# A change to a kernel

A Trainium2 kernel in raw Bass. Each change is traced through the code before it is run; then its result is given, and at the end why.

## The inputs

From the reference program:

~~~python
kernel_name = 'mk_adaln_attn_ffn_d1_seqx_r8_2be867'
~~~

The reference program's inputs, by name, type and shape:

~~~text
x: float32 [128, 32, 256]
itok_B_0_7: int32 [128]
fside_8xS_0: float32 [8, 32]
itok_B_0_6: int32 [128]
L0_cond_weights: float32 [8, 32, 32]
L0_attn_Wq: float32 [256, 256]
L0_attn_bq: float32 [256]
L0_attn_Wk: float32 [256, 256]
L0_attn_bk: float32 [256]
L0_attn_Wv: float32 [256, 256]
L0_attn_bv: float32 [256]
L0_attn_Wo: float32 [256, 256]
L0_attn_bo: float32 [256]
L0_cond2_W: float32 [256, 256]
L0_cond2_A: float32 [8, 16, 256]
L0_cond2_Bm: float32 [8, 256, 16]
L0_cond2_scalings: float32 [8]
L0_ffn_w_gate: float32 [32, 256]
L0_ffn_wg: float32 [32, 256, 128]
L0_ffn_wu: float32 [32, 256, 128]
L0_ffn_wd: float32 [32, 128, 256]
L0_ffn_sg: float32 [256, 256]
L0_ffn_su: float32 [256, 256]
L0_ffn_sd: float32 [256, 256]
~~~

## The kernel

This version passes the check below. Parts that the changes do not touch are left out, as marked.

~~~python
from contextlib import ExitStack
import numpy as np
import concourse.bass as bass
import concourse.mybir as mybir
F32 = mybir.dt.float32
BF16 = mybir.dt.bfloat16
I32 = mybir.dt.int32
U32 = mybir.dt.uint32
ALU = mybir.AluOpType
ACT = mybir.ActivationFunctionType
AX = mybir.AxisListType.X
P = 128
E = 256
S = 32
B = 128
NB = P // S
T = B * S
TILES = T // P
H = 16
D = E // H
KC = E // P
HC = H // KC
XB = 4
SUBJ = 8
RANK = P // 8
MASKED = -1.0e30
NX = 32
F = 128
G = 8
TOP_GROUPS = 3
TOP_K = 6
FC = 2
SLOT_TILES = -(-((T * TOP_K - NX) // P + NX) // 8) * 8
ROWS = T + P
HXW = E + NX
NI = TILES + 1
DCW = P + 2
NDC = -(-NX // 3)
# ... lines 39 to 53 left out
def build(nc, x, subj, fside, adapter, wcond, wq, bq, wk, bk, wv, bv, wo, bo, w2, at, scal, bm,
          alibi, headmask, quadmask, acol, ident, wg,
          wgu, wd, sg, su, sd, tri, tail2, tailr, iotas, ecols, pcol, out):
    with ExitStack() as ctx:
        def sb(name, shape, dt=F32):
            return ctx.enter_context(nc.sbuf_tensor(name, shape, dt))
        def pb(name, shape, dt=F32):
            return ctx.enter_context(nc.psum_tensor(name, shape, dt))
        def sem(name):
            return ctx.enter_context(nc.semaphore(name))
        wsel_dram = nc.dram_tensor("wsel", (B, S * S), F32, kind="Internal").ap()
        bsel_dram = nc.dram_tensor("bsel", (B, S), F32, kind="Internal").ap()
        htab = nc.dram_tensor("htab", (ROWS, HXW), F32, kind="Internal").ap()
        acc = [nc.dram_tensor(f"acc{i}", (ROWS, E), F32, kind="Internal").ap() for i in range(2)]
        wgu_sb = sb("wgu_sb", [P, KC, NX, 2 * F])
        wd_sb = sb("wd_sb", [P, NX, E])
# ... lines 70 to 73 left out
        id_sb = sb("id_sb", [P, P])
        zrow = sb("zrow", [P, HXW])
        phase_a = ExitStack()
        def sb(name, shape, dt=F32):
            return phase_a.enter_context(nc.sbuf_tensor(name, shape, dt))
        def pb(name, shape, dt=F32):
            return phase_a.enter_context(nc.psum_tensor(name, shape, dt))
# ... lines 81 to 130 left out
        def sb(name, shape, dt=F32):
            return ctx.enter_context(nc.sbuf_tensor(name, shape, dt))
        tri_sb = sb("tri_sb", [P, 2, DCW], BF16)
        tail2_sb = sb("tail2_sb", [2, NI], BF16)
        tailr_sb = sb("tailr_sb", [2, DCW], BF16)
        io_sb = sb("io_sb", [NI, 2, SLOT_TILES])
        ec_sb = sb("ec_sb", [NX, 4 * NX + 2])
        pcol_sb = sb("pcol_sb", [P, 1])
        one_b = sb("one_b", [P, 2], BF16)
        dc = sb("dc", [NI, NX, DCW], BF16)
        pr_tab = sb("pr_tab", [NI, SLOT_TILES])
        r0_tab = sb("r0_tab", [P, SLOT_TILES])
        e_tab = sb("e_tab", [1, SLOT_TILES], I32)
        ssil = sb("ssil", [P, FC * P])
        sact = sb("sact", [P, FC * P])
        routing = ExitStack()
        def sb(name, shape, dt=F32):
            return routing.enter_context(nc.sbuf_tensor(name, shape, dt))
# ... lines 149 to 160 left out
        nti = sb("nti", [NX, 2], I32)
        ntf = sb("ntf", [NX, 4])
        e1 = sb("e1", [NX, SLOT_TILES])
        e2 = sb("e2", [NX, SLOT_TILES])
        r0e = sb("r0e", [NX, SLOT_TILES])
        ea = sb("ea", [NX, SLOT_TILES])
        routing.close()
        experts = ExitStack()
        def sb(name, shape, dt=F32):
            return experts.enter_context(nc.sbuf_tensor(name, shape, dt))
        step_sb = sb("step_sb", [NI, 2, P], BF16)
        cnt = sb("cnt", [P, 2])
        cmp = sb("cmp", [P, P])
        idx = sb("idx", [P, 8], U32)
        hx = sb("hx", [P, 8, HXW])
        xa = sb("xa", [P, 2, E + F])
        sidx = sb("sidx", [P, 8], U32)
        sil = sb("sil", [P, 2, F])
        act_x = sb("act_x", [P, 2, F])
        y = sb("y", [P, 4, E])
        iop = sb("iop", [NI, P])
        experts.close()
        fa, fb = wgu_sb[:, 0, :, :], wgu_sb[:, 1, :, :]
        h_flat = hT[:, :, :, :].rearrange("p i c n -> p (i c n)")
        def pb(name, shape, dt=F32):
            return psum_s.enter_context(nc.psum_tensor(name, shape, dt))
        psum_s = ExitStack()
        ps_gu = [pb(f"ps_gu{i}", [P, 512]) for i in range(2)]
        ps_x = [pb(f"ps_x{i}", [P, 512]) for i in range(2)]
        ps_y = [pb(f"ps_y{i}", [P, 512]) for i in range(2)]
        ps_i = pb("ps_i", [P, 256])
        ps_sh = pb("ps_sh", [P, 4 * P])
        early_banks = [ps_sh, ps_y[0], ps_y[1], ps_x[1]]
        ps_r = ps_gu + ps_x
        psum_s.close()
        ld_q, ld_o = sem("ld_q"), sem("ld_o")
        ld_idx, ld_x, ld_w, ld_m = sem("ld_idx"), [sem(f"ld_x{i}") for i in range(XB)], sem("ld_w"), sem("ld_m")
# ... lines 198 to 216 left out
                             "tb_done", "e_ready", "tabs_done", "tabs_ready"))
        steps_begun = sem("steps_begun")
        ztrash, trashed = sem("ztrash"), sem("trashed")
        ld_s = sem("ld_s")
        ld_e = sem("ld_e")
        sgu_done, ssil_ready, sact_ready, sd_done, so_ready = (
            sem(n) for n in ("sgu_done", "ssil_ready", "sact_ready", "sd_done", "so_ready"))
        step_ready, i_done, cmp_ready, idx_ready, sidx_ready, xa_done, xa_ready, gu_done, sil_ready, act_ready, dn_done, y_ready = (
            sem(n) for n in ("step_ready", "i_done", "cmp_ready", "idx_ready", "sidx_ready", "xa_done", "xa_ready", "gu_done",
                             "sil_ready", "act_ready", "dn_done", "y_ready"))
        hx_loaded = [sem(f"hx_loaded{i}") for i in range(8)]
        added = [sem(f"added{i}") for i in range(2)]
        ld_f = [sem(f"ld_f{i}") for i in range(8)]
        f_ready, f_stored = sem("f_ready"), sem("f_stored")
        STEPS, HEAD, TAIL = TILES + 3, 4, 3
        NLW, NLO, NLM = 3, 4, 10
        def live(s, off):
            return 0 <= s - off < TILES
        XSTEPS, XUNROLL, XHEAD, XTAIL = SLOT_TILES + 8, 16, 16, 8
        EARLY = TILES - SLOT_TILES // 8
        FCH = 8
        FR = TILES // FCH
        def shared_now(v, s):
            u = s % 8
            return (v - u + 8 * EARLY, u) if s - u < SLOT_TILES else (None, None)
        def phase_a_over(eng):
            eng.wait_ge(g_ready, TILES)
            eng.wait_ge(hT_kept, TILES)
            for b in range(2):
                eng.wait_ge(x1_stored[b], 16 * TILES // 2)
                eng.wait_ge(h_stored[b], 16 * TILES // 2)
        def alive(s, off):
            return 0 <= s - off < SLOT_TILES
        def experts_window(eng, v, s):
            window = ()
            for at, n, there in ((v - 8, 8, s >= 8), (v, XUNROLL, s < SLOT_TILES)):
                if there:
                    _, values = nc.values_load_multi_w_load_instructions(
                        e_tab[0:1, bass.ds(at, n)], engines=[eng.engine], min_val=0, max_val=NX - 1,
                        skip_runtime_bounds_check_because="a one-hot over the experts makes them")
                    window += tuple(values)
                else:
                    window += (None,) * n
            return window
        block = ctx.enter_context(nc.Block())
        @block.sync
        def _(sp):
# ... lines 264 to 279 left out
            sp.dma_start(htab[T:ROWS, :], zrow[:, :]).then_inc(trashed, 16)
            for a_ in acc:
                sp.dma_start(a_[T:ROWS, :], zrow[:, 0:E]).then_inc(trashed, 16)
            assert NX == TILES
            def stores(v, s):
                if live(s, 0):
                    sp.dma_start(wgu_sb[:, :, bass.ds(v, 1), :], wgu.rearrange("(c p) e n -> p c e n", p=P)[:, :, bass.ds(v, 1), :]).then_inc(ld_e, 16)
                    sp.dma_start(wd_sb[:, bass.ds(v, 1), :], wd.rearrange("e p n -> p e n")[:, bass.ds(v, 1), :]).then_inc(ld_e, 16)
                    sp.dma_start(acc[1][bass.ds(v * P, P), :], zrow[:, 0:E]).then_inc(trashed, 16)
                if s == XB - 1:
                    for w_, d_ in ((sg_sb, sg), (su_sb, su), (sd_sb, sd)):
                        sp.dma_start(w_[:, :, :], d_.rearrange("(c p) n -> p c n", p=P)).then_inc(ld_s, 16)
                if live(s, 2):
                    t, b = v - 2, (s - 2) % 2
                    sp.wait_ge(x1_ready, t + 1)
                    sp.dma_start(acc[0][bass.ds(t * P, P), :], x1[:, b, :]).then_inc(x1_stored[b], 16)
                    if live(s, 2 - XB):
                        n = (s - 2) % XB
                        sp.dma_start(xr[:, n, :], x[bass.ds((t + XB) * P, P), :]).then_inc(ld_x[n], 16)
                        sp.dma_start(cb[:, n, :], bias_by_token[bass.ds((t + XB) * P, P)].partition_broadcast(P)).then_inc(ld_cb[n], 16)
                if live(s, 2):
                    t, b = v - 2, (s - 2) % 2
                    sp.wait_ge(h_ready, t + 1)
                    sp.dma_start(htab[bass.ds(t * P, P), 0:E], hrow[:, b, :]).then_inc(h_stored[b], 16)
            run_steps(sp, STEPS, HEAD, TAIL + XB, XB, stores)
            phase_a_over(sp)
            for t_, d_ in ((tri_sb, tri), (tail2_sb, tail2), (tailr_sb, tailr), (io_sb, iotas), (ec_sb, ecols),
                           (pcol_sb, pcol)):
                sp.dma_start(t_[tuple(slice(None) for _ in t_.shape)], d_).then_inc(ld_c, 16)
            def store_weights():
                sp.wait_ge(w_ready, 1)
                sp.dma_start(htab[0:T, E:HXW].rearrange("(i p) e -> p i e", p=P), rt[:, :, :]).then_inc(w_stored, 16)
            store_weights()
            for p_ in range(2):
                sp.wait_ge(added[p_], 16 * SLOT_TILES // 2)
            rows = [a_[0:T, :].rearrange("(i p) e -> p i e", p=P) for a_ in (*acc, out)]
            for k in range(FCH):
                i_ = slice(k * FR, (k + 1) * FR)
                sp.dma_start(fa[:, i_, :], rows[0][:, i_, :]).then_inc(ld_f[k], 16)
                sp.dma_start(fb[:, i_, :], rows[1][:, i_, :]).then_inc(ld_f[k], 16)
            for k in range(FCH):
                i_ = slice(k * FR, (k + 1) * FR)
                sp.wait_ge(f_ready, 2 * k + 2)
                sp.dma_start(rows[2][:, i_, :], fa[:, i_, :]).then_inc(f_stored, 16)
            sp.wait_ge(f_stored, 16 * FCH)
        @block.gpsimd
        def _(pool):
            pool.wait_ge(ld_idx, 16)
            pool.indirect_dma_start(wsel[:, :], None, wcond, bass.IndirectOffsetOnAxis(subj_sb[:, 0:1], 0)).then_inc(got_w, 16)
            pool.indirect_dma_start(bsel[:, :], None, fside, bass.IndirectOffsetOnAxis(subj_sb[:, 0:1], 0)).then_inc(got_b, 16)
            pool.memset(vp[:, :, :, :, :, :], 0.0).then_inc(zeroed, 1)
            pool.memset(pbd[:, :, :], 0.0).then_inc(zeroed, 1)
# ... lines 332 to 334 left out
            def make_wbd(t, n):
                pool.tensor_tensor(wbd[:, n, :, :], wrow[:, bass.ds(t, 1), :].broadcast_to([P, NB, S]),
                                   qmask_sb[:, :, None].broadcast_to([P, NB, S]), ALU.mult).then_inc(wbd_ready, 1)
            make_wbd(0, 0)
            def steps(v, s):
                if live(s, 0):
                    t = v
                    pool.wait_ge(c_done, t + 1)
                    if s == 0:
                        pool.wait_ge(ld_m, 16 * NLM)
                    pool.tensor_tensor(xr[:, s % XB, :], xr[:, s % XB, :], bo_sb[:, :], ALU.add).then_inc(xbo_ready, 1)
                    if live(s, -1):
                        make_wbd(t + 1, (s + 1) % 2)
# ... lines 348 to 356 left out
                            hmask_sb[:, None, :, None].broadcast_to([P, NB, HC, S]), ALU.mult).then_inc(kbd_ready, 1)
                if live(s, 3):
                    t = v - 3
                    pool.wait_ge(hT_ready, t + 1)
                    pool.tensor_copy(hT[:, bass.ds(t, 1), :, :], hTs[:, (s - 3) % 2, None, :, :]).then_inc(hT_kept, 1)
            run_steps(pool, STEPS, HEAD, TAIL + XB, XB, steps)
            phase_a_over(pool)
            pool.memset(gs[:, :, :], -1.0).then_inc(rfill, 1)
            pool.memset(ts[:, :, :], -1.0).then_inc(rfill, 1)
            pool.memset(selb[:, :, :], 0.0).then_inc(rfill, 1)
            pool.memset(one_b[:, :], 1.0).then_inc(rfill, 1)
            def experts_dma(v, s):
                if alive(s, 1):
                    t = v - 1
                    pool.wait_ge(idx_ready, t + 1)
                    if s - 1 >= 8:
                        pool.wait_ge(act_ready, t - 7)
                        pool.wait_ge(xa_done, t - 7)
                if alive(s, 8):
                    t, p_ = v - 8, (s - 8) % 2
                    pool.wait_ge(y_ready, t + 1)
                    pool.wait_ge(sidx_ready, t + 1)
                    if s - 8 >= 2:
                        pool.wait_ge(added[p_], (t - p_) * 8)
                pool.sem_inc(steps_begun, 1)
                if alive(s, 8):
                    t, p_ = v - 8, (s - 8) % 2
                    pool.wait_ge(trashed, 48 + 16 * TILES)
                    pool.indirect_dma_start(acc[p_], bass.IndirectOffsetOnAxis(sidx[:, (s - 8) % 8:(s - 8) % 8 + 1], 0),
                                            y[:, (s - 8) % 4, :], None, compute_op=ALU.add).then_inc(added[p_], 16)
                if alive(s, 1):
                    pool.wait_ge(w_stored, 16)
                    pool.indirect_dma_start(hx[:, (s - 1) % 8, :], None, htab,
                                            bass.IndirectOffsetOnAxis(idx[:, (s - 1) % 8:(s - 1) % 8 + 1], 0)).then_inc(hx_loaded[(s - 1) % 8], 16)
            run_steps(pool, XSTEPS, XHEAD, XTAIL, XUNROLL, experts_dma)
        @block.scalar
        def _(act):
            act.dma_start(qmask_sb[:, :], quadmask).then_inc(ld_q, 16)
            act.dma_start(hmask_sb[:, :], headmask).then_inc(ld_q, 16)
            act.wait_ge(got_w, 16)
            act.dma_start(wsel_dram, wsel[:, :]).then_inc(put_w, 16)
            act.wait_ge(got_b, 16)
            act.dma_start(bsel_dram, bsel[:, :]).then_inc(put_b, 16)
            for t_, d in ((bq_sb, bq), (bk_sb, bk), (bv_sb, bv)):
                act.dma_start(t_[:, :], d).then_inc(ld_m, 16)
            act.dma_start(bo_sb[:, :], bo.partition_broadcast(P)).then_inc(ld_m, 16)
            act.dma_start(alibi_sb[:, :, :], alibi).then_inc(ld_m, 16)
            act.dma_start(adp_i[:, :], adapter.partition_broadcast(P)).then_inc(ld_m, 16)
            act.dma_start(scal_sb[:, :], scal).then_inc(ld_m, 16)
            act.dma_start(acol_sb[:, :], acol).then_inc(ld_m, 16)
            act.dma_start(id_sb[:, :], ident).then_inc(ld_m, 16)
            act.dma_start(wg_sb[:, :, :], wg.rearrange("(c p) n -> p c n", p=P)).then_inc(ld_m, 16)
            act.wait_ge(ld_m, 16 * NLM)
            act.wait_ge(zeroed, 2)
            def steps(v, s):
# ... lines 412 to 425 left out
                if live(s, 3):
                    t = v - 3
                    act.wait_ge(ht_done, t + 1)
                    if s - 3 >= 2:
                        act.wait_ge(g_done, t - 1)
                        act.wait_ge(hT_kept, t - 1)
                    act.activation(hTs[:, (s - 3) % 2, :, :], ps_t[:, :, :], ACT.Copy).then_inc(hT_ready, 1)
                if live(s, 0):
                    t = v
# ... lines 435 to 445 left out
                if live(s, 2):
                    t = v - 2
                    act.wait_ge(x1t_done, t + 1)
                    if s - 2 >= 1:
                        act.wait_ge(h_done, t)
                    act.activation(x1T[:, :, :], ps_t[:, :, :], ACT.Copy).then_inc(x1T_ready, 1)
                if live(s, 0):
                    t = v
# ... lines 454 to 456 left out
                    for a in range(2):
                        ins = act.activation(vp[:, s % 2, :, a, a, :], ps_cv[:, :, :].rearrange("p c (n a d) -> p (c n) a d", a=2, d=D)[:, :, a, :], ACT.Copy)
                    ins.then_inc(v_ready, 1)
                if live(s, 3):
                    t, q = v - 3, (s - 3) % 4
                    act.wait_ge(g_done, t + 1)
                    act.activation(lgT[q * 32:(q + 1) * 32, bass.ds((t - q) * 32, P)], ps_o[q * 32:(q + 1) * 32, 0:P], ACT.Copy).then_inc(g_ready, 1)
                if live(s, 2):
                    t, b = v - 2, (s - 2) % 2
                    act.wait_ge(h_done, t + 1)
                    if s - 2 >= 2:
                        act.wait_ge(h_stored[b], (t - b) * 8)
                        act.wait_ge(ht_done, t - 1)
                    act.activation(hrow[:, b, :], ps_w[:, :], ACT.Copy).then_inc(h_ready, 1)
            run_steps(act, STEPS, HEAD, TAIL, XB, steps)
            phase_a_over(act)
            act.wait_ge(lsh_ready, 2)
            act.activation(rt[:, :, :], rt[:, :, :], ACT.Exp).then_inc(lex_ready, 1)
            def shared_silu(n8, ps=ps_sh):
                act.wait_ge(sgu_done, n8 + 8)
                if not isinstance(n8, int) or n8 > 0:
                    act.wait_ge(sact_ready, n8)
                act.activation(ssil[:, :], ps[:, 0:FC * P], ACT.Silu).then_inc(ssil_ready, 8)
            def shared_out(n8, ps=ps_sh):
                act.wait_ge(sd_done, n8 + 8)
                act.activation(h_flat[:, bass.ds(n8 * (E // 8), E)], ps[:, 0:E], ACT.Copy).then_inc(so_ready, 8)
            for n in range(EARLY):
                shared_silu(8 * n, early_banks[n])
                if n >= 1:
                    shared_out(8 * (n - 1), early_banks[n - 1])
            shared_out(8 * (EARLY - 1), early_banks[EARLY - 1])
            for n in range(NDC):
                e_ = range(3 * n, min(3 * n + 3, NX))
                act.wait_ge(dc_done, n + 1)
                act.activation(dc[:, e_[0]:e_[-1] + 1, :], ps_r[n % 4][0:NI, 0:len(e_) * DCW].rearrange("p (e n) -> p e n", n=DCW), ACT.Copy).then_inc(dc_read, 1)
            def experts_act(v, s):
                if alive(s, 5):
                    t, b = v - 5, (s - 5) % 2
                    act.wait_ge(gu_done, t + 1)
                    if s - 5 >= 2:
                        act.wait_ge(act_ready, t - 1)
                    act.activation(sil[:, b, :], ps_gu[b][:, 0:F], ACT.Silu).then_inc(sil_ready, 1)
                if alive(s, 4) or alive(s, 6):
                    b = (s - 4) % 2
                    part = slice(0 if alive(s, 4) else E, E + F if alive(s, 6) else E)
                    act.wait_ge(xa_done, v - 3)
                    if s >= 6:
                        act.wait_ge(gu_done, v - 5)
                    if s >= 8:
                        act.wait_ge(dn_done, v - 7)
                    act.activation(xa[:, b, part], ps_x[b][:, part], ACT.Copy).then_inc(xa_ready, 1)
                if alive(s, 7):
                    t = v - 7
                    act.wait_ge(dn_done, t + 1)
                    if s - 7 >= 4:
                        p_ = (s - 7) % 2
                        act.wait_ge(added[p_], (t - p_ - 2) * 8)
                    act.activation(y[:, (s - 7) % 4, :], ps_y[(s - 7) % 2][:, 0:E], ACT.Copy).then_inc(y_ready, 1)
                n8, stage = shared_now(v, s)
                if stage == 4:
                    shared_silu(n8)
                if stage == 7:
                    shared_out(n8)
            run_steps(act, XSTEPS, XHEAD, XTAIL, XUNROLL, experts_act)
        @block.vector
        def _(dve):
            dve.wait_ge(ld_m, 16 * NLM)
            dve.tensor_copy(adp_f[:, :], adp_i[:, :]).then_inc(adp_ready, 1)
            dve.wait_ge(adp_ready, 1)
            dve.tensor_scalar(lmask[:, :], adp_f[:, :], acol_sb[:, 0:1], scal_sb[:, 0:1], ALU.is_equal, ALU.mult).then_inc(lmask_ready, 1)
            dve.wait_ge(lmask_ready, 1)
            def steps(v, s):
                if live(s, 1):
                    t = v - 1
                    dve.wait_ge(s_done, t + 1)
                    dve.scalar_tensor_tensor(sc[:, :, :].rearrange("p h k -> p (h k)"), ps_s[:, :], float(D) ** -0.5,
                                             alibi_sb[:, :, :].rearrange("p h k -> p (h k)"), ALU.mult, ALU.add).then_inc(sc_ready, 1)
                    dve.wait_ge(sc_ready, t + 1)
                    dve.tensor_reduce(mx[:, :], sc[:, :, :], AX, ALU.max).then_inc(mx_ready, 1)
# ... lines 536 to 539 left out
                if live(s, 0):
# ... lines 541 to 545 left out
                    dve.tensor_tensor(cT[:, :, :], ps_cv[:, :, :],
                                      cb[:, s % XB, None, :].broadcast_to([P, KC, P]), ALU.add).then_inc(cT_ready, 1)
                if live(s, 1):
                    t = v - 1
                    dve.wait_ge(ex_ready, t + 1)
                    dve.tensor_reduce(sm[:, :], ex[:, :, :], AX, ALU.add).then_inc(sm_ready, 1)
                    dve.wait_ge(sm_ready, t + 1)
                    dve.reciprocal(rs[:, :], sm[:, :]).then_inc(rs_ready, 1)
                if live(s, 2):
# ... lines 555 to 557 left out
                    if s - 2 >= 2:
                        dve.wait_ge(x1_stored[b], (t - b) * 8)
                        dve.wait_ge(x1t_done, t - 1)
                    dve.tensor_tensor(x1[:, b, :], ps_w[:, :], xr[:, (s - 2) % XB, :], ALU.add).then_inc(x1_ready, 1)
                if live(s, 1):
                    t = v - 1
# ... lines 564 to 570 left out
                    for j in range(NB - 1):
                        q = slice(j * S, (j + 1) * S)
                        dve.transpose(pbd[q, :, q], pr[q, :, :])
                if live(s, 2):
# ... lines 575 to 578 left out
                    dve.tensor_tensor(xam[:, :].rearrange("p (j k) -> p j k", j=NB), ps_a[:, :].rearrange("p (j k) -> p j k", j=NB),
                                      lmask[:, bass.ds(t * NB, NB), None].broadcast_to([P, NB, S]), ALU.mult).then_inc(xam_ready, 1)
                if live(s, 1):
                    q = slice((NB - 1) * S, P)
                    dve.transpose(pbd[q, :, q], pr[q, :, :]).then_inc(pbd_ready, 1)
            run_steps(dve, STEPS, HEAD, TAIL, XB, steps)
            def shared_mult(n8, ps=ps_sh):
                dve.wait_ge(ssil_ready, n8 + 8)
                if not isinstance(n8, int) or n8 > 0:
                    dve.wait_ge(sd_done, n8)
                dve.tensor_tensor(sact[:, :], ssil[:, :], ps[:, FC * P:2 * FC * P], ALU.mult).then_inc(sact_ready, 8)
            assert EARLY == 4
            phase_a_over(dve)
            HT = TILES // 2
# ... lines 593 to 599 left out
            dve.wait_ge(lex_ready, 1)
            dve.tensor_reduce(lsum[:, :], rt[:, :, :], AX, ALU.add).then_inc(rdve, 1)
            dve.wait_ge(rdve, 3)
            dve.reciprocal(lrs[:, :], lsum[:, :]).then_inc(rdve, 1)
# ... lines 604 to 642 left out
            dve.wait_ge(rdve, 16)
            dve.tensor_reduce(wsum[:, :], rt[:, :, :], AX, ALU.add).then_inc(rdve, 1)
            dve.wait_ge(cnt_done, 1)
            dve.wait_ge(ld_c, 96)
            dve.memset(pre[:, 0:1], 0.0).then_inc(rdve, 1)
            dve.tensor_tensor_scan(pre[:, 1:NI], ec_sb[0:NX, 2 * NX:3 * NX], ps_y[0][0:NX, 0:TILES], 0.0, ALU.mult, ALU.add).then_inc(rdve, 1)
            dve.wait_ge(rdve, 19)
            dve.tensor_scalar(nti[:, 0:1], pre[:, TILES:NI], float(P - 1), None, ALU.add).then_inc(rdve, 1)
            dve.wait_ge(rdve, 20)
            dve.tensor_scalar(nti[:, 1:2], nti[:, 0:1], 7, None, ALU.arith_shift_right).then_inc(rdve, 1)
            dve.wait_ge(rdve, 21)
            dve.tensor_copy(ntf[:, 0:1], nti[:, 1:2]).then_inc(nt_ready, 1)
            dve.wait_ge(rdve, 17)
            dve.tensor_scalar(wsum[:, :], wsum[:, :], 1e-20, None, ALU.add).then_inc(rdve, 1)
            dve.wait_ge(rdve, 22)
            dve.reciprocal(wrs[:, :], wsum[:, :]).then_inc(rdve, 1)
            dve.wait_ge(rdve, 23)
            dve.tensor_tensor(rt[:, :, :], rt[:, :, :], wrs[:, :, None].broadcast_to([P, TILES, NX]), ALU.mult).then_inc(w_ready, 1)
            dve.wait_ge(tb_done, 1)
            dve.tensor_copy(ntf[:, 1:2], ps_y[1][0:NX, 0:1]).then_inc(rdve, 1)
            dve.wait_ge(rdve, 24)
            dve.wait_ge(nt_ready, 1)
            dve.scalar_tensor_tensor(ntf[:, 2:3], ntf[:, 0:1], ntf[:, 1:2], ec_sb[:, 4 * NX + 1:4 * NX + 2], ALU.add, ALU.add).then_inc(rdve, 1)
            dve.tensor_scalar(ntf[:, 3:4], ntf[:, 1:2], float(P), None, ALU.mult).then_inc(rdve, 1)
            dve.tensor_scalar(e1[:, :], io_sb[0:NX, 0, :], ntf[:, 1:2], None, ALU.is_ge).then_inc(rdve, 1)
# ... lines 668 to 674 left out
            A_, B_ = ps_y
            dve.tensor_copy(pr_tab[:, :], A_[0:NI, 0:SLOT_TILES]).then_inc(tabs_ready, 1)
            dve.tensor_copy(e_tab[:, :], A_[0:1, 256:256 + SLOT_TILES]).then_inc(tabs_ready, 1)
            dve.tensor_scalar(r0_tab[:, :], B_[:, 0:SLOT_TILES], pcol_sb[:, 0:1], None, ALU.add).then_inc(tabs_ready, 1)
            dve.tensor_copy(iop[:, :], io_sb[0:NI, 0, 0:P]).then_inc(tabs_ready, 1)
            dve.wait_ge(tabs_ready, 4)
            dve.wait_ge(w_stored, 16)
            regs = {}
            def experts_of(v, s):
                regs["e"] = experts_window(dve, v, s)
            def expert(s, off):
                return regs["e"][8 + s % XUNROLL - off]
            def experts_dve(v, s):
                if alive(s, 0):
                    t = v
                    if s >= 2:
                        dve.wait_ge(i_done, t - 1)
                    dve.tensor_scalar(step_sb[:, s % 2, :], iop[:, :], pr_tab[:, bass.ds(t, 1)], None, ALU.is_ge).then_inc(step_ready, 1)
                if alive(s, 5):
                    t, b = v - 5, (s - 5) % 2
                    dve.wait_ge(sil_ready, t + 1)
                    if s - 5 >= 2:
                        dve.wait_ge(xa_done, v - 4)
                    dve.scalar_tensor_tensor(act_x[:, b, :], sil[:, b, :], hx[:, (s - 5) % 8, bass.ds(expert(s, 5) + E, 1)],
                                             ps_gu[b][:, F:2 * F], ALU.mult, ALU.mult).then_inc(act_ready, 1)
                if alive(s, 0):
                    t = v
                    dve.wait_ge(i_done, t + 1)
                    if s >= 1:
                        dve.wait_ge(idx_ready, t)
                    dve.tensor_scalar(cmp[:, :], ps_i[:, 0:P], r0_tab[:, bass.ds(t, 1)], 0.0, ALU.is_le, ALU.add,
                                      accum_out=cnt[:, s % 2:s % 2 + 1]).then_inc(cmp_ready, 1)
                    dve.wait_ge(cmp_ready, t + 1)
                    if s >= 8:
                        dve.wait_ge(hx_loaded[s % 8], (t - s % 8) * 2)
                        dve.wait_ge(sidx_ready, t - 7)
                    dve.tensor_tensor(idx[:, s % 8:s % 8 + 1], ps_i[:, P:P + 1], cnt[:, s % 2:s % 2 + 1], ALU.add).then_inc(idx_ready, 1)
                if alive(s, 5):
                    t = v - 5
                    if s - 5 >= 8:
                        dve.wait_ge(added[(s - 5) % 2], (t - (s - 5) % 2) * 8 - 48)
                    dve.wait_ge(idx_ready, t + 1)
                    dve.tensor_copy(sidx[:, (s - 5) % 8:(s - 5) % 8 + 1], idx[:, (s - 5) % 8:(s - 5) % 8 + 1]).then_inc(sidx_ready, 1)
                n8, stage = shared_now(v, s)
                if stage == 4:
                    shared_mult(n8)
            run_steps(dve, XSTEPS, XHEAD, XTAIL, XUNROLL, experts_dve, experts_of)
            for k in range(FCH):
                i_ = slice(k * FR, (k + 1) * FR)
                dve.wait_ge(ld_f[k], 32)
                dve.tensor_tensor(fa[:, i_, :], fa[:, i_, :], fb[:, i_, :], ALU.add).then_inc(f_ready, 1)
                dve.wait_ge(so_ready, 8 * TILES)
                dve.wait_ge(f_ready, 2 * k + 1)
                dve.tensor_tensor(fa[:, i_, :], fa[:, i_, :], h_flat[:, k * FR * E:(k + 1) * FR * E].rearrange("p (i e) -> p i e", e=E),
                                  ALU.add).then_inc(f_ready, 1)
        @block.tensor
        def _(pe):
            pe.wait_ge(ld_w, 16 * NLW)
            def steps(v, s):
                if live(s, 1):
# ... lines 735 to 738 left out
                    for c in range(KC):
                        pe.wait_ge(kbd_ready, 2 * t + 1 + c)
                        for j in range(NB):
                            ins = pe.matmul(ps_s[j * S:(j + 1) * S, c * HC * S:(c + 1) * HC * S], qT[:, c, j * S:(j + 1) * S],
                                            kbd[:, c, j, :, :].rearrange("p h k -> p (h k)"), start=True, stop=True)
                    ins.then_inc(s_done, 1)
                if live(s, 2):
# ... lines 746 to 814 left out
                if live(s, 2):
# ... lines 816 to 824 left out
                    pe.wait_ge(xam_ready, t + 1)
                    pe.matmul(ps_w[:, :], xam[:, :], bm_sb[:, :], start=False, stop=True).then_inc(h_done, 1)
            run_steps(pe, STEPS, HEAD, TAIL, XB, steps)
            phase_a_over(pe)
# ... lines 829 to 833 left out
            def shared_gate_up(n8, parts, ps=ps_sh):
                if 0 in parts and ps is ps_sh and (not isinstance(n8, int) or n8 > 0):
                    pe.wait_ge(so_ready, n8)
                for part in parts:
                    w_, m = (sg_sb, su_sb)[part // FC], part % FC
                    for c in range(KC):
                        ins = pe.matmul(ps[:, part * P:(part + 1) * P], w_[:, c, m * P:(m + 1) * P],
                                        h_flat[:, bass.ds(n8 * (E // 8) + c * P, P)], start=(c == 0), stop=(c == KC - 1))
                if 3 in parts:
                    ins.then_inc(sgu_done, 8)
            def shared_down(n8, parts, ps=ps_sh):
                pe.wait_ge(sact_ready, n8 + 8)
                for m in parts:
                    ins = pe.matmul(ps[:, 0:E], sact[:, m * P:(m + 1) * P], sd_sb[:, m, :], start=(m == 0), stop=(m == FC - 1))
                if FC - 1 in parts:
                    ins.then_inc(sd_done, 8)
            def choices():
                pe.wait_ge(selb_ready, 1)
                pe.wait_ge(ld_c, 96)
                pe.wait_ge(so_ready, 8 * EARLY)
                for t in range(TILES):
                    ins = pe.matmul(ps_y[0][0:NX, t:t + 1], selb[:, :, t + 1], one_b[:, 0:1], start=True, stop=True)
                ins.then_inc(cnt_done, 1)
            def increments(groups):
                for n in groups:
                    if n >= 4:
                        pe.wait_ge(dc_read, n - 3)
                    for k, e_ in enumerate(range(3 * n, min(3 * n + 3, NX))):
                        o_ = ps_r[n % 4][0:NI, k * DCW:(k + 1) * DCW]
                        pe.matmul(o_, selb[:, e_, 1:NI + 1], tri_sb[:, 0, :], start=True, stop=False)
                        pe.matmul(o_, selb[:, e_, 0:NI], tri_sb[:, 1, :], start=False, stop=False)
                        ins = pe.matmul(o_, tail2_sb[:, :], tailr_sb[:, :], start=False, stop=True)
                    ins.then_inc(dc_done, 1)
            def first_tiles():
                pe.wait_ge(nt_ready, 1)
                pe.matmul(ps_y[1][0:NX, 0:1], ec_sb[0:NX, 0:NX], ntf[:, 0:1], start=True, stop=True).then_inc(tb_done, 1)
            def slot_tables():
                pe.wait_ge(e_ready, 2)
                A_, B_ = ps_y
                pe.matmul(A_[0:NI, 0:SLOT_TILES], pre[:, :], e2[:, :], start=True, stop=False)
                pe.matmul(A_[0:NI, 0:SLOT_TILES], ec_sb[0:NX, 3 * NX:4 * NX + 1][:, 0:NI], ea[:, :], start=False, stop=True)
                pe.matmul(A_[0:NX, 256:256 + SLOT_TILES], ec_sb[0:NX, NX:2 * NX], e2[:, :], start=True, stop=True)
                for q in range(4):
                    ins = pe.matmul(B_[q * 32:(q + 1) * 32, 0:SLOT_TILES], ec_sb[0:NX, 2 * NX:3 * NX], ea[:, :], start=True, stop=True)
                ins.then_inc(tabs_done, 1)
            for n in range(EARLY):
                shared_gate_up(8 * n, range(4), early_banks[n])
            for n in range(EARLY):
                shared_down(8 * n, range(FC), early_banks[n])
            choices()
            increments(range(4))
            first_tiles()
            increments(range(4, 7))
            slot_tables()
            increments(range(7, NDC))
            pe.wait_ge(tabs_ready, 4)
            pe.wait_ge(dc_read, NDC)
            pe.wait_ge(ld_e, 32 * NX)
            regs = {}
            def experts_of(v, s):
                regs["e"] = experts_window(pe, v, s)
            def expert(s, off):
                return regs["e"][8 + s % XUNROLL - off]
            def experts_pe(v, s):
                if alive(s, 5):
                    t, b = v - 5, (s - 5) % 2
                    pe.wait_ge(xa_ready, t + 1)
                    if s - 5 >= 2:
                        pe.wait_ge(act_ready, t - 1)
                    for c in range(KC):
                        ins = pe.matmul(ps_gu[b][:, 0:2 * F], xa[:, b, c * P:(c + 1) * P],
                                        wgu_sb[:, c, bass.ds(expert(s, 5), 1), :].rearrange("p e n -> p (e n)"), start=(c == 0), stop=(c == KC - 1))
                    ins.then_inc(gu_done, 1)
                if alive(s, 4) or alive(s, 6):
                    b = (s - 4) % 2
                    if s >= 6:
                        pe.wait_ge(xa_ready, v - 5)
                    if alive(s, 4):
                        t = v - 4
                        pe.wait_ge(hx_loaded[(s - 4) % 8], (t - (s - 4) % 8) * 2 + 16)
                        for c in range(KC):
                            ins = pe.transpose(ps_x[b][:, c * P:(c + 1) * P], hx[:, (s - 4) % 8, c * P:(c + 1) * P], id_sb[:, :])
                    if alive(s, 6):
                        pe.wait_ge(act_ready, v - 5)
                        ins = pe.transpose(ps_x[b][:, E:E + F], act_x[:, (s - 6) % 2, :], id_sb[:, :])
                    ins.then_inc(xa_done, 1)
                if alive(s, 7):
                    t, b = v - 7, (s - 7) % 2
                    pe.wait_ge(xa_ready, v - 4)
                    if s - 7 >= 2:
                        pe.wait_ge(y_ready, t - 1)
                    pe.matmul(ps_y[b][:, 0:E], xa[:, (s - 5) % 2, E:E + F], wd_sb[:, bass.ds(expert(s, 7), 1), :].rearrange("p e n -> p (e n)"), start=True, stop=True).then_inc(dn_done, 1)
                n8, stage = shared_now(v, s)
                if stage is not None and stage < 4:
                    shared_gate_up(n8, [stage])
                if stage in (5, 6):
                    shared_down(n8, [stage - 5])
                if alive(s, 0):
                    t = v
                    pe.wait_ge(step_ready, t + 1)
                    if s >= 1:
                        pe.wait_ge(idx_ready, t)
                    pe.matmul(ps_i[:, 0:DCW], step_sb[:, s % 2, :], dc[:, bass.ds(expert(s, 0), 1), :].rearrange("p e n -> p (e n)"), start=True, stop=True).then_inc(i_done, 1)
            run_steps(pe, XSTEPS, XHEAD, XTAIL, XUNROLL, experts_pe, experts_of)
def kernel(**inputs):
    import concourse.bacc as bacc
    from concourse.bass_utils import run_bass_kernel_spmd
    c = np.ascontiguousarray
    given = {k: np.asarray(v) for k, v in inputs.items()}
    attn = {k[8:]: v for k, v in given.items() if k.startswith("L0_attn_")}
    cond2 = {k[9:]: v for k, v in given.items() if k.startswith("L0_cond2_")}
    ffn = {k[7:]: v for k, v in given.items() if k.startswith("L0_ffn_")}
    def column(bias):
        return c(bias.reshape(KC, P).T)
# ... lines 948 to 958 left out
    aps = {name: nc.dram_tensor(name, a.shape, mybir.dt.from_np(a.dtype), kind="ExternalInput").ap()
           for name, a in arrays.items()}
    aps["out"] = nc.dram_tensor("out", (T, E), F32, kind="ExternalOutput").ap()
# ... lines 962 to 964 left out
def shape_tables():
    bf16 = mybir.dt.np(BF16)
    p, e, j = np.arange(P), np.arange(NX), np.arange(SLOT_TILES)
    slopes = np.array([2.0 ** (-8.0 * (h + 1) / H) for h in range(H)], np.float32)
    query, key = p % S, np.arange(S)
# ... lines 970 to 984 left out
    return dict(alibi=alibi, ident=np.eye(P, dtype=np.float32),
# ... lines 986 to 988 left out
                tri=tri.astype(bf16), tail2=tail2.astype(bf16), tailr=tailr.astype(bf16),
                iotas=np.ascontiguousarray(np.broadcast_to(np.stack([j, P * j]).astype(np.float32), (NI, 2, SLOT_TILES))),
                ecols=ecols)
~~~

## The check

Each version is built for the chip and then run in the instruction-level simulator with its race detector on. The run must end, and the outputs must be finite and agree with the reference within bounds. A version can fail by a data race, a semaphore race, a deadlock, NaN or inf, wrong values, a read of memory that it has not written, or a refusal by the build. The simulator fills memory that was never written with NaN and refuses most reads of bytes that still belong to an earlier tile. The race detector takes semaphore waits and drains, with what follows from them, as order. Queue order serves between TensorE's matmuls and transposes, except in the row-tile case below; on another engine it does not order a compute instruction's write after an earlier compute instruction's read, whatever the distance. It also counts as data races, when nothing orders them, two engines on one PSUM bank and 32-partition quadrant, reads included; two matmuls from different row tiles of one tiling mode into one bank and quadrant; and two Pool instructions in which different Q7 cores both read or both write the same 16 partitions, the cores being counted from each operand's start partition. A wait on an engine's compute instruction covers its earlier compute instructions. Most reads of SBUF or PSUM bytes last written under another tensor's name are refused, padding included.

## Change 1, to the kernel above

~~~diff
--- before.py
+++ after.py
@@ -176,7 +176,7 @@
         xa = sb("xa", [P, 2, E + F])
         sidx = sb("sidx", [P, 8], U32)
         sil = sb("sil", [P, 2, F])
-        act_x = sb("act_x", [P, 2, F])
+        act_x = sb("act_x", [P, 4, F])
         y = sb("y", [P, 4, E])
         iop = sb("iop", [NI, P])
         experts.close()
@@ -232,7 +232,7 @@
         NLW, NLO, NLM = 3, 4, 10
         def live(s, off):
             return 0 <= s - off < TILES
-        XSTEPS, XUNROLL, XHEAD, XTAIL = SLOT_TILES + 8, 16, 16, 8
+        XSTEPS, XUNROLL, XHEAD, XTAIL = SLOT_TILES + 9, 16, 16, 9
         EARLY = TILES - SLOT_TILES // 8
         FCH = 8
         FR = TILES // FCH
@@ -372,18 +372,18 @@
                     if s - 1 >= 8:
                         pool.wait_ge(act_ready, t - 7)
                         pool.wait_ge(xa_done, t - 7)
-                if alive(s, 8):
-                    t, p_ = v - 8, (s - 8) % 2
+                if alive(s, 9):
+                    t, p_ = v - 9, (s - 9) % 2
                     pool.wait_ge(y_ready, t + 1)
                     pool.wait_ge(sidx_ready, t + 1)
-                    if s - 8 >= 2:
+                    if s - 9 >= 2:
                         pool.wait_ge(added[p_], (t - p_) * 8)
                 pool.sem_inc(steps_begun, 1)
-                if alive(s, 8):
-                    t, p_ = v - 8, (s - 8) % 2
+                if alive(s, 9):
+                    t, p_ = v - 9, (s - 9) % 2
                     pool.wait_ge(trashed, 48 + 16 * TILES)
-                    pool.indirect_dma_start(acc[p_], bass.IndirectOffsetOnAxis(sidx[:, (s - 8) % 8:(s - 8) % 8 + 1], 0),
-                                            y[:, (s - 8) % 4, :], None, compute_op=ALU.add).then_inc(added[p_], 16)
+                    pool.indirect_dma_start(acc[p_], bass.IndirectOffsetOnAxis(sidx[:, (s - 9) % 8:(s - 9) % 8 + 1], 0),
+                                            y[:, (s - 9) % 4, :], None, compute_op=ALU.add).then_inc(added[p_], 16)
                 if alive(s, 1):
                     pool.wait_ge(w_stored, 16)
                     pool.indirect_dma_start(hx[:, (s - 1) % 8, :], None, htab,
@@ -490,28 +490,28 @@
                 act.wait_ge(dc_done, n + 1)
                 act.activation(dc[:, e_[0]:e_[-1] + 1, :], ps_r[n % 4][0:NI, 0:len(e_) * DCW].rearrange("p (e n) -> p e n", n=DCW), ACT.Copy).then_inc(dc_read, 1)
             def experts_act(v, s):
+                if alive(s, 4) or alive(s, 7):
+                    b = (s - 4) % 2
+                    part = slice(0 if alive(s, 4) else E, E + F if alive(s, 7) else E)
+                    act.wait_ge(xa_done, v - 3)
+                    if s >= 6:
+                        act.wait_ge(gu_done, v - 5)
+                    if s >= 9:
+                        act.wait_ge(dn_done, v - 8)
+                    act.activation(xa[:, b, part], ps_x[b][:, part], ACT.Copy).then_inc(xa_ready, 1)
                 if alive(s, 5):
                     t, b = v - 5, (s - 5) % 2
                     act.wait_ge(gu_done, t + 1)
                     if s - 5 >= 2:
                         act.wait_ge(act_ready, t - 1)
                     act.activation(sil[:, b, :], ps_gu[b][:, 0:F], ACT.Silu).then_inc(sil_ready, 1)
-                if alive(s, 4) or alive(s, 6):
-                    b = (s - 4) % 2
-                    part = slice(0 if alive(s, 4) else E, E + F if alive(s, 6) else E)
-                    act.wait_ge(xa_done, v - 3)
-                    if s >= 6:
-                        act.wait_ge(gu_done, v - 5)
-                    if s >= 8:
-                        act.wait_ge(dn_done, v - 7)
-                    act.activation(xa[:, b, part], ps_x[b][:, part], ACT.Copy).then_inc(xa_ready, 1)
-                if alive(s, 7):
-                    t = v - 7
+                if alive(s, 8):
+                    t = v - 8
                     act.wait_ge(dn_done, t + 1)
-                    if s - 7 >= 4:
-                        p_ = (s - 7) % 2
+                    if s - 8 >= 4:
+                        p_ = (s - 8) % 2
                         act.wait_ge(added[p_], (t - p_ - 2) * 8)
-                    act.activation(y[:, (s - 7) % 4, :], ps_y[(s - 7) % 2][:, 0:E], ACT.Copy).then_inc(y_ready, 1)
+                    act.activation(y[:, (s - 8) % 4, :], ps_y[(s - 8) % 2][:, 0:E], ACT.Copy).then_inc(y_ready, 1)
                 n8, stage = shared_now(v, s)
                 if stage == 4:
                     shared_silu(n8)
@@ -693,9 +693,9 @@
                 if alive(s, 5):
                     t, b = v - 5, (s - 5) % 2
                     dve.wait_ge(sil_ready, t + 1)
-                    if s - 5 >= 2:
-                        dve.wait_ge(xa_done, v - 4)
-                    dve.scalar_tensor_tensor(act_x[:, b, :], sil[:, b, :], hx[:, (s - 5) % 8, bass.ds(expert(s, 5) + E, 1)],
+                    if s - 5 >= 4:
+                        dve.wait_ge(xa_done, v - 5)
+                    dve.scalar_tensor_tensor(act_x[:, (s - 5) % 4, :], sil[:, b, :], hx[:, (s - 5) % 8, bass.ds(expert(s, 5) + E, 1)],
                                              ps_gu[b][:, F:2 * F], ALU.mult, ALU.mult).then_inc(act_ready, 1)
                 if alive(s, 0):
                     t = v
@@ -895,16 +895,7 @@
             def expert(s, off):
                 return regs["e"][8 + s % XUNROLL - off]
             def experts_pe(v, s):
-                if alive(s, 5):
-                    t, b = v - 5, (s - 5) % 2
-                    pe.wait_ge(xa_ready, t + 1)
-                    if s - 5 >= 2:
-                        pe.wait_ge(act_ready, t - 1)
-                    for c in range(KC):
-                        ins = pe.matmul(ps_gu[b][:, 0:2 * F], xa[:, b, c * P:(c + 1) * P],
-                                        wgu_sb[:, c, bass.ds(expert(s, 5), 1), :].rearrange("p e n -> p (e n)"), start=(c == 0), stop=(c == KC - 1))
-                    ins.then_inc(gu_done, 1)
-                if alive(s, 4) or alive(s, 6):
+                if alive(s, 4) or alive(s, 7):
                     b = (s - 4) % 2
                     if s >= 6:
                         pe.wait_ge(xa_ready, v - 5)
@@ -913,16 +904,25 @@
                         pe.wait_ge(hx_loaded[(s - 4) % 8], (t - (s - 4) % 8) * 2 + 16)
                         for c in range(KC):
                             ins = pe.transpose(ps_x[b][:, c * P:(c + 1) * P], hx[:, (s - 4) % 8, c * P:(c + 1) * P], id_sb[:, :])
-                    if alive(s, 6):
-                        pe.wait_ge(act_ready, v - 5)
-                        ins = pe.transpose(ps_x[b][:, E:E + F], act_x[:, (s - 6) % 2, :], id_sb[:, :])
+                    if alive(s, 7):
+                        pe.wait_ge(act_ready, v - 6)
+                        ins = pe.transpose(ps_x[b][:, E:E + F], act_x[:, (s - 7) % 4, :], id_sb[:, :])
                     ins.then_inc(xa_done, 1)
-                if alive(s, 7):
-                    t, b = v - 7, (s - 7) % 2
+                if alive(s, 5):
+                    t, b = v - 5, (s - 5) % 2
+                    pe.wait_ge(xa_ready, t + 1)
+                    if s - 5 >= 2:
+                        pe.wait_ge(act_ready, t - 1)
+                    for c in range(KC):
+                        ins = pe.matmul(ps_gu[b][:, 0:2 * F], xa[:, b, c * P:(c + 1) * P],
+                                        wgu_sb[:, c, bass.ds(expert(s, 5), 1), :].rearrange("p e n -> p (e n)"), start=(c == 0), stop=(c == KC - 1))
+                    ins.then_inc(gu_done, 1)
+                if alive(s, 8):
+                    t, b = v - 8, (s - 8) % 2
                     pe.wait_ge(xa_ready, v - 4)
-                    if s - 7 >= 2:
+                    if s - 8 >= 2:
                         pe.wait_ge(y_ready, t - 1)
-                    pe.matmul(ps_y[b][:, 0:E], xa[:, (s - 5) % 2, E:E + F], wd_sb[:, bass.ds(expert(s, 7), 1), :].rearrange("p e n -> p (e n)"), start=True, stop=True).then_inc(dn_done, 1)
+                    pe.matmul(ps_y[b][:, 0:E], xa[:, (s - 5) % 2, E:E + F], wd_sb[:, bass.ds(expert(s, 8), 1), :].rearrange("p e n -> p (e n)"), start=True, stop=True).then_inc(dn_done, 1)
                 n8, stage = shared_now(v, s)
                 if stage is not None and stage < 4:
                     shared_gate_up(n8, [stage])
~~~

### Trace

1. Diff hunks, in order.
   - `act_x` grows from 2 to 4 slots of F, adding 2*128*4 = 1024 bytes per partition.
   - `XSTEPS, XTAIL` become `SLOT_TILES + 9` and 9.
   - `experts_dma`: the scatter moves from offset 8 to 9 (`y_ready`, `sidx_ready`, `added`, `sidx`, `y`).
   - `experts_act`: the `xa` copy moves ahead of the Silu, its second half is taken at offset 7, and its `dn_done` wait becomes `v - 8` from s 9. The `y` copy moves to offset 8.
   - `experts_dve`: `act_x` is indexed mod 4, with wait `xa_done >= v - 5`.
   - `experts_pe`: transposes come first, with `act_x` transposed at offset 7 (wait `act_ready >= v - 6`). Gate-up follows at offset 5, then the down matmul at offset 8.

2. Constants. T = 128*32 = 4096 and TILES = 32. (4096*6 - 32)//128 = 191, plus 32 gives 223, rounded up to a multiple of 8: SLOT_TILES = 224. EARLY = 32 - 28 = 4, matching `assert EARLY == 4`. XSTEPS = 233, so s runs 0 to 232. The unrolled part runs 16 to 223, which is 13 groups of 16, and the tail is s = 224 to 232. The body of `run_steps` is left out; v is taken as the step number, as `t = v` with `alive(s, 0)` uses it.

3. Do the expert registers reach offset 8? `regs["e"][8 + s % XUNROLL - off]` at s%16 = 0 and off 8 gives index 0, which `experts_window` loads from `e_tab` at v-8. In the tail, s = 231 gives index 7, tile 223. `alive(232, 8)` is false, since 224 is not below 224. The `there` test `s >= 8` covers off 8 from s = 16, the first step at which that index is below 8. The index stays inside the window.

4. `act_x` reuse. DVE at step s writes slot (s-5)%4, previously holding tile s-9. That tile is transposed at PE step s-2, after which `xa_done` counts (s-2)-3 = s-5. The wait is `xa_done >= v - 5`, first at s = 9 with value 4, reached by PE step 7, where tile 0 is transposed. A semaphore closes this write after read.

5. PE reading `act_x`: at step s, tile s-7 needs `act_ready >= s-6`, and the wait is `v - 6`. At s = 7 that is 1, the first increment. Its output goes to `ps_x[b][:, E:E+F]` with b = s%2. The previous reader of that bank is ACT step s-2, after which `xa_ready` is s-5; `pe.wait_ge(xa_ready, v - 5)` covers it. The bank holds 384 of its 512 fp32 columns.

6. `xa` reuse. ACT step s overwrites slot s%2, filled at step s-2. Gate-up at PE step s-1 reads its 0:E part and leaves `gu_done` at s-5; the wait is `v - 5`. Down at PE step s-1 reads `xa[:, (s-6)%2, E:]` and leaves `dn_done` at s-8; the wait is `v - 8` from s = 9. Data match: down at step s handles tile s-8 from the slot ACT filled at step s-1, whose transposed tile was (s-1)-7 = s-8, and `xa_ready >= v - 4` is the count after ACT step s-1. Order and contents agree in the middle of the loop.

7. `ps_gu`, `sil`, `ps_y`, `y`. Gate-up of tile t waits `act_ready >= t - 1`, so tile t-2 is read out of the bank by DVE, itself behind `sil_ready`. The Silu's wait on `act_ready` is unchanged. `ps_y[t%2]` waits `y_ready >= t - 1`. `y` slot t%4 at t = 4 waits `added[0] >= 16`, meaning tile 0's scatter; the count is still one scatter in flight per parity, since Pool waits `(t - p_) * 8` first. These pair up.

8. `sidx` and `hx`. DVE writes `sidx` for t = 8 at s = 13 after `added[0] >= 16`; Pool issues tile 0 at its step 9, which needs `y_ready >= 1` from ACT step 8. None of that needs DVE step 13. Pool's gather of tile t at step t+1 follows `act_ready` and `xa_done >= t - 7`. Tile t-8 leaves `xa_done` at t-7, since its hx transpose is at PE step t-4. No cycle arises in the steady loop.

9. New order within a step. PE transposes of step s need `xa_ready` s-5 and `act_ready` s-6, from ACT step s-2 and DVE step s-2. ACT's copy needs PE's transposes of step s, plus `gu_done` and `dn_done` of step s-1. PE gate-up of s needs ACT's copy of step s-1. ACT's Silu of s follows PE's gate-up of s. No loop appears for a middle step such as s = 100: ACT waits xa_done 97, gu_done 95 and dn_done 92, all issued by PE step 100 or earlier.

10. Ends of the loop: does every wait have enough increments? `gu_done` is incremented only under `alive(s, 5)`, s = 5 to 228, so its final value is 224. ACT's copy now runs while `alive(s, 4) or alive(s, 7)`, so its last step is s = 230 (230-7 = 223 < 224).
    - s = 229: `act.wait_ge(gu_done, v - 5)` asks 224, which is met.
    - s = 230: it asks 225. No line increments `gu_done` a 225th time, and no printed line clears it.
    
    With the former offset 6, the last copy was s = 229 and asked exactly 224; the extra step moved past the end of the counter while `if s >= 6` kept no upper bound.

11. Consequences. ACT stops before the copy of tile 223's `act_x`, so `xa_ready` stays at 226. PE at s = 231 needs `xa_ready >= 227` for the last down matmul and stops too. `y_ready` never reaches 224, so Pool waits at s = 232, and the sync queue waits on `added[1] >= 16 * 112` without end. The other tail waits are reachable: PE at s = 230 asks xa_ready 225 and act_ready 224, and ACT at s = 230 asks xa_done 227, the final count, and dn_done 222.

12. Operand legality: the moved instructions keep their engines and memories. The Trainium skill's PSUM page bars unordered sharing of a bank and quadrant between engines, and steps 5 to 7 found each such pair semaphore-ordered. The added KiB lies in the `experts` stack; the total cannot be formed from the printed lines.

13. Weighing. The slot depths and steady-state counts agree, so no race or wrong value is expected earlier. The unreachable `gu_done >= 225` at ACT step 230 is met on every schedule, before any output is stored. The forecast is a hang in the pipeline's drain. The only reservation is the unseen `run_steps`, which would have to pass a v other than the step number.

Verdict before the run: it deadlocks (chance of passing: 3 in 100).

### Result

The version deadlocked.

~~~text
DeadlockException: Deadlock detected!
simulate(): machine quiescent with 6 timeline(s) still parked — deadlock:
  The program has branches, so an instruction said to be still to come may never run.
  Core 0: ACT is stuck at I-1944 (EventSemaphore, just before kernel.py:501): gu_done (Sem195) is 224 and must be >= 225. Everything found on this core that adds to it has run; PE I-5707 (Matmult, kernel.py:917) is the last in program order.
  Core 0: SP is stuck at I-336 (EventSemaphore, just before kernel.py:318): added0 (Sem208) is 1776 and must be >= 1792. PL I-1146 (DMACopy, kernel.py:385) would add 16, but comes 3 instructions after I-1141, where PL is stuck.
  Core 0: DVE is stuck at I-3429 (TensorTensor, kernel.py:725): ld_f0 (Sem210) is 0 and must be >= 32. SP I-337 (DMACopy, kernel.py:318) would add 16, but comes 1 instruction after I-336, where SP is stuck; 1 more instruction would add to it.
  Core 0: PE is stuck at I-5730 (EventSemaphore, just before kernel.py:925): xa_ready (Sem194) is 226 and must be >= 227. ACT I-1945 (Activation, kernel.py:501) would add 1, but comes 1 instruction after I-1944, where ACT is stuck.
  Core 0: PL is stuck at I-1141 (EventSemaphore, just before kernel.py:385): y_ready (Sem199) is 222 and must be >= 223. ACT I-1948 (Activation, kernel.py:514) would add 1, but comes 3 instructions after I-1944, where ACT is stuck; 1 more instruction would add to it.
~~~

## Trying a fix

Step 10 found it: ACT's copy at s = 230 asks `gu_done` for 225, while the message shows 224 with every increment run. That copy writes only columns from E, which gate-up never reads. The wait needs an upper bound at s = 229, which `alive(s, 6)` gives.

~~~diff
--- before.py
+++ after.py
@@ -495,5 +495,5 @@
                     part = slice(0 if alive(s, 4) else E, E + F if alive(s, 7) else E)
                     act.wait_ge(xa_done, v - 3)
-                    if s >= 6:
+                    if alive(s, 6):
                         act.wait_ge(gu_done, v - 5)
                     if s >= 9:
~~~

`alive(s, 6)` keeps the wait for s = 6 to 229, so the largest count asked is 224. At s = 230 `xa_done` 227 and `dn_done` 222 still guard the copy. `xa_ready` then reaches 227, and the last down matmul, `y` copy and scatter follow. No allocation changes. What remains is a fault after s = 230 that the stop hid; the printed tail waits all recount as reachable. Chance of passing: 93 in 100.

The patched version passed the check.

The patched version passed, so ACT's copy at s = 230 and everything after it ran, and no further fault was hidden; it was not run on a chip. The patch cures the fault. It removes only a wait that could not be met, keeps the `gu_done` wait for s = 6 to 229, and gives up no overlap and no part of the change. No other printed wait needs mending.

## Why change 1 failed

The rule comes from the code: `wait_ge` passes only once enough increments have run, and `gu_done` is incremented only under `alive(s, 5)`. Before the change the copy's offset 6 made its last step the one whose count equals the final total, so the open-ended `if s >= 6` was harmless.

A chip would hang too: the Trainium skill's page on debugging hangs names unsatisfiable semaphore waits as a cause, and no further increment exists.

The trace in hindsight. The forecast was right, and step 10 decided it.

Step 11 is false in two places. "Pool waits at s = 232": ACT's stopped step 230 also holds the `y` copy of tile 222, so Pool already waits at s = 231, for `y_ready` 223. "the sync queue waits on `added[1] >= 16 * 112`": SP waits on `added[0]`, which comes first and stands at 16 * 111.

Step 2 took v as the step number with `run_steps` left out; the counts reported agree with that. The patched version bears out the slot reuse of steps 4 to 8 for the checker.

To carry over. When a software-pipelined stage is moved to a later offset, recompute each of its waits at its new last step, above all one whose guard has no upper bound, and compare the count asked with the total number of increments the producer ever makes.
